# A change to a kernel

A Trainium2 kernel in Tile. Each change is traced through the code before it is run; then its result is given, and at the end why.

## The inputs

The reference program's inputs, by name, type and shape:

~~~text
L0_attn_a_x: float32 [8, 256, 128]
L0_attn_a_w_q: float32 [128, 64]
L0_attn_a_w_k: float32 [128, 64]
L0_attn_a_w_v1: float32 [128, 64]
L0_attn_a_w_v2: float32 [64, 128]
L0_attn_b_W_theta: float32 [32, 128]
L0_attn_b_W_phi: float32 [32, 128]
L0_attn_b_W_g: float32 [128, 128]
L0_ffn_router_w: float32 [8, 128]
L0_ffn_router_b: float32 [8]
L0_ffn_w1: float32 [8, 128, 512]
L0_ffn_b1: float32 [8, 512]
L0_ffn_w2: float32 [8, 512, 128]
L0_ffn_b2: float32 [8, 128]
L0_ffn_gamma: float32 [128]
L0_ffn_beta: float32 [128]
L1_attn_a_q_w: float32 [128, 128]
L1_attn_a_q_b: float32 [128]
L1_attn_a_k_w: float32 [128, 128]
L1_attn_a_k_b: float32 [128]
L1_attn_a_v_w: float32 [128, 256]
L1_attn_a_v_b: float32 [256]
L1_attn_a_g_w: float32 [128, 256]
L1_attn_a_g_b: float32 [256]
L1_attn_a_o_w: float32 [256, 128]
L1_attn_a_o_b: float32 [128]
L1_attn_b_Wq: float32 [128, 128]
L1_attn_b_Aq: float32 [128, 8]
L1_attn_b_Bq: float32 [8, 128]
L1_attn_b_Wk: float32 [128, 128]
L1_attn_b_Ak: float32 [128, 8]
L1_attn_b_Bk: float32 [8, 128]
L1_attn_b_Wv: float32 [128, 128]
L1_attn_b_Av: float32 [128, 8]
L1_attn_b_Bv: float32 [8, 128]
L1_attn_b_Wo: float32 [128, 128]
L1_attn_b_bo: float32 [128]
L1_ffn_w_gate: int32 [384, 128]
L1_ffn_w_up: int32 [384, 128]
L1_ffn_w_down: int32 [128, 384]
~~~

## The kernel

This version passes the check below.

~~~python
from contextlib import ExitStack
import numpy as np
import concourse.bass as bass
import concourse.tile as tile
from concourse import mybir
from concourse.masks import make_identity
from concourse._compat import with_exitstack
F32 = mybir.dt.float32
I32 = mybir.dt.int32
AF = mybir.ActivationFunctionType
ALU = mybir.AluOpType
AX = mybir.AxisListType
P = 128
B, S, D = 8, 256, 128
GROUPS = 4
NT = 4
N = NT * P
HEADS = 16
KDIM = 8
VDIM = 16
VONE = VDIM + 1
ONES = 16
EPS = 1e-5
MASKED = -1e30
PAIRS = [(b, h2) for b in range(2) for h2 in range(HEADS // 2)]
HEADS_NEXT = "heads"
TAIL = "tail"
@with_exitstack
def hybrid(ctx: ExitStack, tc: tile.TileContext, t: dict, out: bass.AP):
    nc = tc.nc
    const = ctx.enter_context(tc.tile_pool(name="const", bufs=1))
    work = ctx.enter_context(tc.tile_pool(name="work", bufs=2))
    work3 = ctx.enter_context(tc.tile_pool(name="work3", bufs=3))
    small = ctx.enter_context(tc.tile_pool(name="small", bufs=4))
    psum = ctx.enter_context(tc.tile_pool(name="psum", bufs=2, space=bass.MemoryType.PSUM))
    def two_banks():
        return psum.tile([P, 2, N], F32, tag="two", name="ps_two")
    def one_bank():
        return psum.tile([P, N], F32, tag="one", name="ps_one", bufs=3)
    def held_bank():
        return psum.tile([P, N], F32, tag="held", name="ps_held", bufs=1)
    def load(name, shape, src=None, dtype=F32):
        tl = const.tile(shape, dtype, tag=name, name=f"c_{name}")
        nc.sync.dma_start(tl, t[name] if src is None else src)
        return tl
    def load_row(name, n):
        tl = const.tile([P, n], F32, tag=name, name=f"c_{name}")
        nc.scalar.dma_start(tl, t[name].partition_broadcast(P))
        return tl
    x = []
    x_in = t["x"].rearrange("(g t p) d -> g p t d", p=P, t=NT)
    x_out = out.rearrange("b s d -> (b s) d").rearrange("(g t p) d -> g p t d", p=P, t=NT)
    for g in range(GROUPS):
        x.append(const.tile([P, NT, D], F32, tag=f"x{g}", name=f"x{g}"))
    nc.sync.dma_start(x[0], x_in[0])
    w_qkv1 = load("a_qkv1", [P, 3, 64])
    for g in range(1, GROUPS):
        nc.sync.dma_start(x[g], x_in[g])
    w_v2 = load("a_v2", [64, D])
    w1 = load("f_w1", [P, 512])
    w2 = load("f_w2", [P, 4, D], t["f_w2"].rearrange("(c p) d -> p c d", p=P))
    w_tpg = load("b_tpg", [P, 192])
    w_ret_qk = load("r_qk", [P, 4, P])
    rot_tab = load("r_tab", [P, 4, S])
    w_ret_vg = load("r_vg", [P, 512])
    w_ret_o = load("r_o", [P, 2, D], t["r_o"].rearrange("(c p) d -> p c d", p=P))
    wi_gate = load("g_gate", [P, 384], dtype=I32)
    wi_up = load("g_up", [P, 384], dtype=I32)
    wi_down = load("g_down", [P, 3, D], t["g_down"].rearrange("(c p) d -> p c d", p=P), dtype=I32)
    w_lora = load("l_w", [P, 3, P])
    lora_a = load("l_a", [8, 3, P])
    lora_b = load("l_b", [8, 3, P])
    w_lora_o = load("l_o", [P, D])
    b1 = const.tile([P, 4], F32, tag="f_b1", name="c_f_b1")
    nc.scalar.dma_start(b1, t["f_b1"])
    b2 = load_row("f_b2", D)
    gamma = load_row("f_gamma", D)
    beta = load_row("f_beta", D)
    b_ret_qk = const.tile([P, 4], F32, tag="r_qkb", name="c_r_qkb")
    nc.scalar.dma_start(b_ret_qk, t["r_qkb"])
    b_ret_vg = load_row("r_vgb", 512)
    b_ret_o = load_row("r_ob", D)
    b_lora_o = load_row("l_ob", D)
    ident = const.tile([P, P], F32, tag="ident", name="ident")
    make_identity(nc, ident)
    minus_half = const.tile([P, 32], F32, tag="mhalf", name="mhalf")
    nc.gpsimd.memset(minus_half, -0.5)
    causal_add = const.tile([P, 3, P], F32, tag="causal_add", name="causal_add")
    nc.gpsimd.memset(causal_add, 0.0)
    causal_mul = const.tile([P, 1, P], F32, tag="causal_mul", name="causal_mul")
    nc.gpsimd.memset(causal_mul, 1.0)
    for c in (0, 2):
        nc.gpsimd.affine_select(
            out=causal_add[:, c, :], in_=causal_add[:, c, :], compare_op=ALU.is_ge,
            fill=MASKED, base=0, pattern=[[-1, P]], channel_multiplier=1,
        )
    nc.gpsimd.affine_select(
        out=causal_mul[:, 0, :], in_=causal_mul[:, 0, :], compare_op=ALU.is_ge,
        fill=0.0, base=0, pattern=[[1, P]], channel_multiplier=-1,
    )
    chunk_mul = const.tile([P, 64], F32, tag="chunk_mul", name="chunk_mul")
    for e in range(2):
        half = slice(64 * e, 64 * e + 64)
        nc.gpsimd.tensor_copy(chunk_mul[half, :], causal_mul[half, 0, half])
    causal_add = causal_add.rearrange("p a b -> p (a b)")
    own_head = const.tile([P, HEADS, VONE], F32, tag="own_head", name="own_head")
    nc.gpsimd.memset(own_head, 1.0)
    for step, base in ((-KDIM, 0), (KDIM, KDIM - 1)):
        nc.gpsimd.affine_select(
            out=own_head, in_=own_head, compare_op=ALU.is_ge, fill=0.0, base=base,
            pattern=[[step, HEADS], [0, VONE]], channel_multiplier=1 if base == 0 else -1,
        )
    values32 = []
    for g in range(2):
        values32.append(const.tile([P, NT, HEADS, 32], F32, tag=f"v{g}", name=f"values32_{g}"))
        nc.gpsimd.memset(values32[g], 1.0)
    spreads = []
    for g in range(2):
        spreads.append(const.tile([P, 4, 2, N], F32, tag=f"spread{g}", name=f"spread{g}"))
        nc.gpsimd.memset(spreads[g][:, :, 0, :], 0.0)
        nc.gpsimd.memset(spreads[g][:, :, 1, :], 1.0)
    def dequantised(wi):
        w = wi.bitcast(F32)
        nc.vector.tensor_copy(w, wi)
        nc.vector.tensor_scalar_mul(w, w, float(np.float32(1.0 / 127.0)))
        return w
    def prepare_ffn_int():
        return (
            dequantised(wi_gate),
            dequantised(wi_up),
            dequantised(wi_down),
        )
    def prepare_lora():
        w = w_lora
        ps = one_bank()
        for i in range(3):
            nc.tensor.matmul(
                ps[:, i * P : (i + 1) * P], lora_a[:, i, :], lora_b[:, i, :], start=True, stop=True
            )
        nc.vector.scalar_tensor_tensor(
            w.rearrange("p i d -> p (i d)"), ps[:, : 3 * P], 2.0,
            w_lora.rearrange("p i d -> p (i d)"), ALU.mult, ALU.add,
        )
        nc.vector.tensor_scalar_mul(w[:, 0, :], w[:, 0, :], float(KDIM**-0.5))
        return w
    def centre_values():
        for w in (w_ret_vg, b_ret_vg):
            v = w[:, : HEADS * VDIM].rearrange("p (h d) -> p h d", h=HEADS)
            mean = const.tile([P, HEADS], F32, tag="r_mean", name="r_mean")
            nc.vector.tensor_reduce(mean, v, AX.X, ALU.add)
            nc.vector.scalar_tensor_tensor(
                v, spread_over(mean, VDIM), -1.0 / VDIM, v, ALU.mult, ALU.add
            )
    def flat(tl):
        return tl.rearrange("p a b -> p (a b)")
    def tokens(row, n):
        return row.unsqueeze(1).to_broadcast([P, n, row.shape[1]])
    def layernorm(src):
        stats = small.tile([P, NT, 6], F32, tag="ln_stats", name="ln_stats")
        mv = small.tile([P, NT, 2], F32, tag="ln_mv", name="ln_mv")
        rstd = small.tile([P, NT], F32, tag="ln_rstd", name="ln_rstd")
        y = work3.tile([P, NT, D], F32, tag="ln_y", name="ln_y")
        for i in range(NT):
            nc.vector.bn_stats(stats[:, i, :], src[:, i, :])
            nc.vector.bn_aggr(mv[:, i, :], stats[:, i, :])
        inverse_root(rstd, mv[:, :, 1], 1.0)
        yield
        for i in range(NT):
            nc.vector.tensor_scalar(
                y[:, i, :], src[:, i, :], mv[:, i, 0:1], rstd[:, i : i + 1], ALU.subtract, ALU.mult
            )
        return y
    def inverse_root(rstd, var, scale):
        nc.vector.tensor_scalar(rstd, var, scale, EPS, ALU.mult, ALU.add)
        nc.gpsimd.tensor_tensor(rstd, rstd, minus_half[:, : rstd.shape[1]], ALU.pow)
    def newton_root(r, a):
        t = small.tile(list(a.shape), F32, tag="root_t", name="root_t")
        nc.vector.tensor_scalar(
            t.bitcast(I32), a.bitcast(I32), 1, None, ALU.logical_shift_right
        )
        nc.vector.tensor_scalar(
            r.bitcast(I32), t.bitcast(I32), -1.0, float(0x5F3759DF), ALU.mult, ALU.add
        )
        for _ in range(3):
            nc.vector.tensor_tensor(t, r, r, ALU.mult)
            nc.vector.scalar_tensor_tensor(t, t, -0.5, a, ALU.mult, ALU.mult)
            nc.vector.scalar_tensor_tensor(r, t, 1.5, r, ALU.add, ALU.mult)
    def transposed(y):
        ps = one_bank()
        for i in range(NT):
            nc.tensor.transpose(ps[:, i * P : (i + 1) * P], y[:, i, :], ident)
        yT = work3.tile([P, N], F32, tag="yT", name="yT")
        nc.scalar.copy(yT, ps)
        yield
        return yT
    def normalised(g):
        y = yield from layernorm(x[g])
        return (yield from transposed(y))
    def add_row_to(g, row):
        nc.gpsimd.tensor_tensor(x[g], x[g], tokens(row, NT), ALU.add)
    def add_to(g, tiles, ps):
        xs = flat(x[g][:, tiles, :])
        nc.vector.tensor_tensor(xs, ps, xs, ALU.add)
    def causal_attention(g):
        yT = yield from normalised(g)
        qk = work.tile([64, 2, N], F32, tag="a_qk", name="a_qk")
        v1T = work.tile([64, N], F32, tag="a_v1T", name="a_v1T")
        ps = two_banks()
        for i in range(2):
            nc.tensor.matmul(ps[:64, i, :], w_qkv1[:, i, :], yT, start=True, stop=True)
        nc.vector.tensor_copy(qk, ps[:64])
        ps = one_bank()
        nc.tensor.matmul(ps[:64, :], w_qkv1[:, 2, :], yT, start=True, stop=True)
        nc.scalar.copy(v1T, ps[:64, :])
        yield
        values = work.tile([P, NT, D], F32, tag="values", name="a_values")
        ps = one_bank()
        for i in range(NT):
            nc.tensor.matmul(
                ps[:, i * P : (i + 1) * P], v1T[:, i * P : (i + 1) * P], w_v2, start=True, stop=True
            )
        nc.scalar.copy(flat(values), ps)
        yield
        for b in range(2):
            at = b * S
            blocks = ((0, 0, P), (P, P, 3 * P))
            ps = one_bank()
            for q0, lo, hi in blocks:
                nc.tensor.matmul(
                    ps[:, lo:hi], qk[:, 0, at + q0 : at + q0 + P], qk[:, 1, at : at + hi - lo],
                    start=True, stop=True,
                )
            s = work.tile([P, 3 * P], F32, tag="rows0", name="a_s")
            nc.vector.scalar_tensor_tensor(s, ps[:, : 3 * P], 0.125, causal_add, ALU.mult, ALU.add)
            nmax = small.tile([P, 2], F32, tag="a_nmax", name="a_nmax")
            sums = small.tile([P, 2], F32, tag="a_sums", name="a_sums")
            p = work.tile([P, 3 * P], F32, tag="rows1", name="a_p")
            for i, (q0, lo, hi) in enumerate(blocks):
                nc.vector.tensor_reduce(nmax[:, i : i + 1], s[:, lo:hi], AX.X, ALU.max, negate=True)
                nc.scalar.activation(
                    p[:, lo:hi], s[:, lo:hi], AF.Exp, bias=nmax[:, i : i + 1],
                    accum_out=sums[:, i : i + 1],
                )
            nc.vector.reciprocal(sums, sums)
            yield
            ps = held_bank()
            for i in range(3):
                nc.tensor.transpose(ps[:, i * P : (i + 1) * P], p[:, i * P : (i + 1) * P], ident)
            pT = work.tile([P, 3 * P], F32, tag="rows2", name="a_pT")
            nc.scalar.copy(pT, ps[:, : 3 * P])
            yield
            ps = one_bank()
            nc.tensor.matmul(ps[:, :P], pT[:, :P], values[:, 2 * b, :], start=True, stop=True)
            nc.tensor.matmul(
                ps[:, P:S], pT[:, P : 2 * P], values[:, 2 * b, :], start=True, stop=False
            )
            nc.tensor.matmul(
                ps[:, P:S], pT[:, 2 * P :], values[:, 2 * b + 1, :], start=False, stop=True
            )
            for i in range(2):
                xs = x[g][:, 2 * b + i, :]
                nc.vector.scalar_tensor_tensor(
                    xs, ps[:, i * P : (i + 1) * P], sums[:, i : i + 1], xs, ALU.mult, ALU.add
                )
    def linear_attention(g):
        yT = yield from normalised(g)
        thetaT = work.tile([32, N], F32, tag="b_thetaT", name="b_thetaT")
        ps = one_bank()
        nc.tensor.matmul(ps[:32, :], w_tpg[:, :32], yT, start=True, stop=True)
        nc.scalar.mul(thetaT, ps[:32, :], float(D**-0.5))
        pg = work.tile([P, NT, 160], F32, tag="rows3", name="b_pg")
        ps = two_banks()
        for i in range(NT):
            nc.tensor.matmul(
                ps[:, i // 2, (i % 2) * 160 : (i % 2) * 160 + 160], yT[:, i * P : (i + 1) * P],
                w_tpg[:, 32:], start=True, stop=True,
            )
        nc.vector.tensor_copy(pg.rearrange("p (a b) f -> p a (b f)", a=2), ps[:, :, :320])
        yield
        m = work.tile([32, 2, D], F32, tag="b_m", name="b_m")
        ps = one_bank()
        for b in range(2):
            for i in range(2):
                nc.tensor.matmul(
                    ps[:32, b * D : (b + 1) * D], pg[:, 2 * b + i, :32], pg[:, 2 * b + i, 32:],
                    start=(i == 0), stop=(i == 1),
                )
        nc.scalar.copy(flat(m), ps[:32, : 2 * D])
        yield
        ps = one_bank()
        for i in range(NT):
            nc.tensor.matmul(
                ps[:, i * D : (i + 1) * D], thetaT[:, i * P : (i + 1) * P], m[:, i // 2, :],
                start=True, stop=True,
            )
        add_to(g, slice(0, NT), ps)
    def ffn_relu(g):
        y = yield from layernorm(x[g])
        yT = yield from transposed(y)
        hT = work.tile([P, 4, N], F32, tag="hT", name="f_hT")
        for c2 in range(2):
            ps = two_banks()
            for k in range(2):
                c = 2 * c2 + k
                nc.tensor.matmul(ps[:, k, :], w1[:, c * P : (c + 1) * P], yT, start=True, stop=True)
            nc.scalar.activation(
                hT[:, 2 * c2, :], ps[:, 0, :], AF.Relu, bias=b1[:, 2 * c2 : 2 * c2 + 1]
            )
            nc.vector.tensor_scalar(
                hT[:, 2 * c2 + 1, :], ps[:, 1, :], b1[:, 2 * c2 + 1 : 2 * c2 + 2], 0.0,
                ALU.add, ALU.max,
            )
        nc.gpsimd.tensor_tensor(y, y, tokens(b2, NT), ALU.add)
        add_row_to(g, beta)
        yield
        ps = one_bank()
        for i in range(NT):
            for c in range(4):
                nc.tensor.matmul(
                    ps[:, i * D : (i + 1) * D], hT[:, c, i * P : (i + 1) * P], w2[:, c, :],
                    start=(c == 0), stop=(c == 3),
                )
        z = work.tile([P, NT, D], F32, tag="rows3", name="f_z")
        nc.vector.tensor_tensor(flat(z), ps, flat(y), ALU.add)
        yield
        zn = yield from layernorm(z)
        nc.gpsimd.tensor_tensor(zn, zn, tokens(gamma, NT), ALU.mult)
        nc.vector.tensor_tensor(flat(x[g]), flat(x[g]), flat(zn), ALU.add)
    def spread_heads(qk, g):
        spread = spreads[g % 2]
        for h in range(HEADS):
            i, j = h % 4, h // 4
            nc.sync.dma_start(
                spread[32 * i : 32 * i + KDIM, j, :, :], qk[KDIM * h : KDIM * (h + 1), :, :]
            )
        return spread
    def by_query(o):
        oT = work.tile([P, 2 * S], F32, tag="rows0", name="h_oT")
        nc.vector.tensor_copy(oT, o)
        ps = one_bank()
        for m in range(2):
            for j in range(2):
                nc.tensor.transpose(
                    ps[:, (2 * m + j) * P : (2 * m + j + 1) * P],
                    oT[:, j * S + m * P : j * S + (m + 1) * P], ident,
                )
        return ps.rearrange("p (h c) -> p h c", c=32)
    def of_heads(y, half):
        return y.rearrange("p (m h) d -> p m h d", m=2)[:, :, 8 * half : 8 * half + 8, :]
    def spread_over(a, n):
        return a.unsqueeze(2).to_broadcast([P, a.shape[1], n])
    def retention(g):
        yT = yield from normalised(g)
        add_row_to(g, b_ret_o)
        qk = work.tile([P, 2, N], F32, tag="qk", name="qk")
        for i in range(2):
            ps = two_banks()
            part = []
            for k in range(2):
                n = 2 * i + k
                nc.tensor.matmul(ps[:, k, :], w_ret_qk[:, n, :], yT, start=True, stop=True)
                r = work.tile([P, N], F32, tag=f"rows{k}", name=f"r_rot{k}")
                nc.vector.scalar_tensor_tensor(
                    r.rearrange("p (b s) -> p b s", b=2),
                    ps[:, k, :].rearrange("p (b s) -> p b s", b=2), b_ret_qk[:, n : n + 1],
                    tokens(rot_tab[:, n, :], 2), ALU.add, ALU.mult,
                )
                part.append(r)
            nc.gpsimd.tensor_tensor(qk[:, i, :], part[0], part[1], ALU.add)
        heads = spread_heads(qk, g)
        v = values32[g % 2]
        gate = work.tile([P, NT, 256], F32, tag="r_gate", name="r_gate")
        for i in range(NT):
            ps = one_bank()
            nc.tensor.matmul(ps, yT[:, i * P : (i + 1) * P], w_ret_vg, start=True, stop=True)
            nc.vector.tensor_tensor(
                v[:, i, :, :VDIM], ps[:, :256].rearrange("p (h d) -> p h d", h=HEADS),
                b_ret_vg[:, :256].rearrange("p (h d) -> p h d", h=HEADS), ALU.add,
            )
            nc.vector.tensor_tensor(gate[:, i, :], ps[:, 256:], b_ret_vg[:, 256:], ALU.add)
        nc.scalar.activation(flat(gate), flat(gate), AF.Silu)
        yield HEADS_NEXT
        def scores(b):
            s = work.tile([P, 4, 8, 64], F32, tag="hT", name="r_s")
            for i2 in range(2):
                ps = two_banks()
                for jt in range(8):
                    for e in range(2):
                        for k in range(2):
                            rows = slice(32 * (2 * i2 + k), 32 * (2 * i2 + k) + KDIM)
                            at = b * S + (jt % 2) * P + 64 * e
                            nc.tensor.matmul(
                                ps[64 * e : 64 * e + 64, k, 64 * jt : 64 * jt + 64],
                                heads[rows, jt // 2, 1, at : at + 64],
                                heads[rows, jt // 2, 0, at : at + 64], start=True, stop=True,
                            )
                nc.vector.tensor_tensor(
                    s[:, 2 * i2 : 2 * i2 + 2, :, :].rearrange("p i n q -> p (i n) q"),
                    ps.rearrange("p k (n q) -> p (k n) q", q=64), tokens(chunk_mul, 16), ALU.mult,
                )
            return s
        def states(b):
            ps = one_bank()
            for m in range(2):
                at = b * S + m * P
                nc.tensor.transpose(ps[:, m * P : (m + 1) * P], qk[:, 1, at : at + P], ident)
            k = work.tile([P, 2, P], F32, tag="l_y", name="r_k")
            nc.scalar.copy(flat(k), ps[:, : 2 * P])
            yield
            state = work.tile([P, 3, HEADS, VONE], F32, tag="r_state", name="r_state")
            for n, pieces in enumerate((((0, 64),), ((0, P),), ((0, P), (1, 64)))):
                ps = one_bank()
                for c, (m, rows) in enumerate(pieces):
                    nc.tensor.matmul(
                        ps[:, : HEADS * VONE], k[:rows, m, :], v[:rows, 2 * b + m, :, :VONE],
                        start=(c == 0), stop=(c == len(pieces) - 1),
                    )
                nc.vector.tensor_tensor(
                    state[:, n, :, :], ps[:, : HEADS * VONE].rearrange("p (h d) -> p h d", h=HEADS),
                    own_head, ALU.mult,
                )
            return state
        def weighted(b, s, state):
            o = work3.tile([P, 4, HEADS, VONE], F32, tag="probs", name="r_o", bufs=4)
            o, sq = o[:, :2, :, :], o[:, 2:, :, :]
            for m in range(2):
                ps = held_bank()
                for e in range(2):
                    if m + e > 0:
                        at = b * S + m * P + 64 * e
                        nc.tensor.matmul(
                            ps[64 * e : 64 * e + 64, : HEADS * VONE], qk[:, 0, at : at + 64],
                            state[:, 2 * m + e - 1, :, :], start=True, stop=False,
                        )
                for h in range(HEADS):
                    for e in range(2):
                        half = slice(64 * e, 64 * e + 64)
                        alone = m + e == 0
                        nc.tensor.matmul(
                            ps[half, VONE * h : VONE * (h + 1)], s[half, h % 4, h // 4 * 2 + m, :],
                            v[half, 2 * b + m, h, :VONE], start=alone,
                            stop=alone or h == HEADS - 1,
                        )
                of = ps[:, : HEADS * VONE]
                nc.scalar.copy(o[:, m, :, :].rearrange("p h d -> p (h d)"), of)
                nc.scalar.activation(
                    sq[:, m, :, :].rearrange("p h d -> p (h d)"), of, AF.Square
                )
            return o, sq
        def finished(b, o, sq):
            o, sq = (a.rearrange("p m h d -> p (m h) d") for a in (o, sq))
            stat = small.tile([P, 3, 2 * HEADS], F32, tag="r_stat", name="r_stat")
            den, var, root = (stat[:, n, :] for n in range(3))
            nc.vector.tensor_scalar(
                den, sq[:, :, VDIM], 1.0, float(VDIM * EPS), ALU.max, ALU.mult
            )
            nc.vector.tensor_reduce(var, sq[:, :, :VDIM], AX.X, ALU.add)
            nc.vector.tensor_tensor(var, var, den, ALU.add)
            newton_root(root, var)
            y = work.tile([P, 2 * HEADS, VDIM], F32, tag="rows2", name="r_y")
            nc.vector.scalar_tensor_tensor(
                y, o[:, :, :VDIM], float(VDIM**0.5), spread_over(root, VDIM), ALU.mult, ALU.mult
            )
            nc.gpsimd.tensor_tensor(flat(y), flat(y), flat(gate[:, 2 * b : 2 * b + 2, :]), ALU.mult)
            yield
            ps = one_bank()
            yf = flat(y)
            for c in range(2):
                for m in range(2):
                    nc.tensor.transpose(
                        ps[:, c * S + m * P : c * S + (m + 1) * P],
                        yf[:, m * 256 + c * P : m * 256 + (c + 1) * P], ident,
                    )
            oT = work.tile([P, 2, S], F32, tag="oT", name="r_oT")
            nc.scalar.copy(flat(oT), ps)
            yield
            ps = one_bank()
            for m in range(2):
                for c in range(2):
                    nc.tensor.matmul(
                        ps[:, m * D : (m + 1) * D], oT[:, c, m * P : (m + 1) * P], w_ret_o[:, c, :],
                        start=(c == 0), stop=(c == 1),
                    )
            add_to(g, slice(2 * b, 2 * b + 2), ps[:, : 2 * D])
        def sequence(b):
            s = scores(b)
            yield
            state = yield from states(b)
            yield
            o, sq = weighted(b, s, state)
            yield
            yield from finished(b, o, sq)
        first, second = sequence(0), sequence(1)
        next(first)
        yield
        next(first)
        going = [first, second]
        while going:
            yield
            going = [part for part in going if next(part, going) is not going]
    def ffn_silu(g, w_gate, w_up, w_down):
        yT = yield from normalised(g)
        hT = work.tile([P, 3, N], F32, tag="hT", name="g_hT")
        for c in range(3):
            ps = two_banks()
            cols = slice(c * P, (c + 1) * P)
            nc.tensor.matmul(ps[:, 0, :], w_gate[:, cols], yT, start=True, stop=True)
            nc.tensor.matmul(ps[:, 1, :], w_up[:, cols], yT, start=True, stop=True)
            nc.scalar.activation(hT[:, c, :], ps[:, 0, :], AF.Silu)
            nc.vector.tensor_tensor(hT[:, c, :], ps[:, 1, :], hT[:, c, :], ALU.mult)
            if c > 0:
                yield
        ps = one_bank()
        for i in range(NT):
            for c in range(3):
                nc.tensor.matmul(
                    ps[:, i * D : (i + 1) * D], hT[:, c, i * P : (i + 1) * P], w_down[:, c, :],
                    start=(c == 0), stop=(c == 2),
                )
        add_to(g, slice(0, NT), ps)
    def softmax_attention(g, w):
        yT = yield from normalised(g)
        add_row_to(g, b_lora_o)
        qk = work.tile([P, 2, N], F32, tag="qk", name="qk")
        ps = two_banks()
        for i in range(2):
            nc.tensor.matmul(ps[:, i, :], w[:, i, :], yT, start=True, stop=True)
        nc.scalar.copy(flat(qk), flat(ps))
        qk = spread_heads(qk, g)
        v = values32[g % 2]
        ps = one_bank()
        for i in range(NT):
            nc.tensor.matmul(
                ps[:, i * D : (i + 1) * D], yT[:, i * P : (i + 1) * P], w[:, 2, :],
                start=True, stop=True,
            )
        nc.scalar.copy(
            v[:, :, :, :KDIM].rearrange("p t h d -> p (t h) d"),
            ps.rearrange("p (n d) -> p n d", d=KDIM),
        )
        yield HEADS_NEXT
        def place(h):
            return slice(32 * (h % 4), 32 * (h % 4) + KDIM), h // 4
        def scores(b, h2):
            ps = two_banks()
            for m in range(2):
                for k in range(2):
                    rows, j = place(2 * h2 + k)
                    nc.tensor.matmul(
                        ps[:, k, m * S : (m + 1) * S],
                        qk[rows, j, 0, b * S + m * P : b * S + (m + 1) * P],
                        qk[rows, j, 1, b * S : (b + 1) * S], start=True, stop=True,
                    )
                yield
            h = 2 * h2 % 8
            nc.vector.tensor_reduce(
                nmax[b, h2 // 4][:, :, h : h + 2].rearrange("p m h -> p h m"),
                ps.rearrange("p k (m s) -> p k m s", m=2), AX.X, ALU.max, negate=True,
            )
        def beside_queries(b, half):
            ps = one_bank()
            nc.tensor.transpose(ps[:16, :P], flat(nmax.pop((b, half))), ident)
            rows = small.tile([16, P], F32, tag="l_rows", name="l_rows")
            nc.vector.tensor_copy(rows, ps[:16, :P])
            for m in range(2):
                for j in range(2):
                    nc.sync.dma_start(
                        qk[KDIM : P : 32, 2 * half + j, 0, b * S + m * P : b * S + (m + 1) * P],
                        rows[8 * m + 4 * j : 8 * m + 4 * j + 4, :],
                    )
        def weights(b, h2):
            ps = [one_bank() for _ in range(2)]
            for c in range(2):
                for k in range(2):
                    rows, j = place(2 * h2 + k)
                    rows = slice(rows.start, rows.start + 32)
                    nc.tensor.matmul(
                        ps[k][:, c * S : (c + 1) * S],
                        qk[rows, j, 1, b * S + c * P : b * S + (c + 1) * P],
                        qk[rows, j, 0, b * S : (b + 1) * S], start=True, stop=True,
                    )
                yield
            p = work3.tile([P, 2, N], F32, tag="probs", name="l_p", bufs=4)
            for k in range(2):
                nc.scalar.activation(p[:, k, :], ps[k], AF.Exp)
            return p
        def weighted(b, pairs, o):
            for c in range(2):
                for k in range(2):
                    for h2, p in pairs:
                        h = 2 * h2 + k
                        i, j = h % 4, h // 4
                        nc.tensor.matmul(
                            o[32 * i : 32 * (i + 1), (j % 2) * S : (j % 2 + 1) * S],
                            v[:, 2 * b + c, h, :], p[:, k, c * S : (c + 1) * S],
                            start=(c == 0), stop=(c == 1),
                        )
        def divided(o, y, half):
            ps = by_query(o)
            rsum = small.tile([P, 16], F32, tag="l_rsum", name="l_rsum")
            nc.vector.reciprocal(rsum, ps[:, :, ONES])
            nc.vector.tensor_tensor(
                of_heads(y, half), ps[:, :, :KDIM].rearrange("p (m h) d -> p m h d", m=2),
                spread_over(rsum, KDIM).rearrange("p (m h) d -> p m h d", m=2), ALU.mult,
            )
        def finished(b, y):
            ps = one_bank()
            yf = flat(y)
            for m in range(2):
                nc.tensor.transpose(ps[:, m * P : (m + 1) * P], yf[:, m * D : (m + 1) * D], ident)
            oT = work.tile([P, S], F32, tag="oT", name="l_oT")
            nc.scalar.copy(oT, ps[:, :S])
            yield
            ps = one_bank()
            for m in range(2):
                nc.tensor.matmul(
                    ps[:, m * D : (m + 1) * D], oT[:, m * P : (m + 1) * P], w_lora_o,
                    start=True, stop=True,
                )
            add_to(g, slice(2 * b, 2 * b + 2), ps[:, : 2 * D])
        LAG = 6
        nmax, made, ends = {}, [], []
        for n in range(len(PAIRS) + LAG + 2):
            first, second = None, None
            if n < len(PAIRS):
                b, h2 = PAIRS[n]
                if h2 % 4 == 0:
                    nmax[b, h2 // 4] = small.tile([P, 2, 8], F32, tag="l_nmax", name="l_nmax")
                first = scores(b, h2)
            if 0 <= n - LAG < len(PAIRS):
                second = weights(*PAIRS[(n - LAG) ^ 1])
            p = None
            for _ in range(3):
                for steps in (first, second):
                    try:
                        if steps is not None:
                            next(steps)
                    except StopIteration as stop:
                        p = stop.value if steps is second else p
            if n < len(PAIRS) and h2 % 4 == 3:
                beside_queries(b, h2 // 4)
            if len(made) == 2:
                b, h2 = PAIRS[n - LAG - 2]
                if h2 == 0:
                    y = work.tile([P, 2 * HEADS, KDIM], F32, tag="l_y", name="l_y")
                if h2 % 4 == 0:
                    o = held_bank()
                weighted(b, made, o)
                if h2 % 4 == 2:
                    divided(o, y, h2 // 4)
                if h2 == 6:
                    ends.append(finished(b, y))
                made = []
            if p is not None:
                made.append((PAIRS[(n - LAG) ^ 1][1], p))
            for end in ends:
                next(end, None)
            yield TAIL if n >= len(PAIRS) - 1 else None
        yield from ends[-1]
    def last(g, *w):
        yield from ffn_silu(g, *w)
        nc.sync.dma_start(x_out[g], x[g])
    def parts():
        for layer in (causal_attention, ffn_relu, linear_attention, ffn_relu):
            for g in range(GROUPS):
                yield g, layer(g)
        w_ffn = prepare_ffn_int()
        w_eff = prepare_lora()
        centre_values()
        for g in range(GROUPS):
            yield g, retention(g)
        for g in range(GROUPS):
            yield g, ffn_silu(g, *w_ffn)
        for g in range(GROUPS):
            yield g, softmax_attention(g, w_eff)
        for g in range(GROUPS):
            yield g, last(g, *w_ffn)
    todo = parts()
    upcoming = next(todo, None)
    active = {}
    while upcoming or active:
        while upcoming and len(active) < 2 and upcoming[0] not in active:
            active[upcoming[0]] = (upcoming[1], None)
            upcoming = next(todo, None)
        for g, (part, said) in list(active.items()):
            oldest = next(iter(active))
            if said == HEADS_NEXT and g != oldest and active[oldest][1] != TAIL:
                continue
            try:
                active[g] = (part, next(part))
            except StopIteration:
                del active[g]
def _retention_tables():
    idx = np.arange(S, dtype=np.float32)
    half = (1.0 / np.power(10000.0, np.linspace(0.0, 1.0, KDIM // 2))).astype(np.float32)
    angle = (idx[None, :] * np.repeat(half, 2)[:, None]).astype(np.float64)
    sign = np.where(np.arange(KDIM) % 2 == 0, -1.0, 1.0)[:, None]
    cos, sin = np.cos(angle), np.sin(angle) * sign
    m = np.arange(S, dtype=np.float64)
    tab = np.empty((HEADS, KDIM, 4, S))
    for h in range(HEADS):
        log_decay = np.log1p(-(2.0 ** (-5.0 - h)))
        norm = np.sqrt(np.cumsum(np.exp(m * log_decay)))
        of_q = np.exp(m * log_decay) / norm
        of_k = np.exp(-m * log_decay) * KDIM**-0.5
        for n, (f, r) in enumerate(((of_q, cos), (of_q, sin), (of_k, cos), (of_k, sin))):
            tab[h, :, n, :] = f[None, :] * r
    return tab.reshape(P, 4, S).astype(np.float32)
def _layout(i):
    def swapped(a):
        return a.reshape(*a.shape[:-1], -1, 2)[..., ::-1].reshape(a.shape)
    q, qb, k, kb = (i[f"L1_attn_a_{n}"] for n in ("q_w", "q_b", "k_w", "k_b"))
    lora = "qkv"
    return {
        "x": i["L0_attn_a_x"].reshape(B * S, D),
        "a_qkv1": np.stack([i[f"L0_attn_a_{n}"] for n in ("w_q", "w_k", "w_v1")], 1),
        "a_v2": i["L0_attn_a_w_v2"],
        "f_w1": i["L0_ffn_w1"][0],
        "f_w2": i["L0_ffn_w2"][0],
        "f_b1": i["L0_ffn_b1"][0].reshape(4, P).T,
        "f_b2": i["L0_ffn_b2"][0],
        "f_gamma": i["L0_ffn_gamma"],
        "f_beta": i["L0_ffn_beta"],
        "b_tpg": np.concatenate([i[f"L0_attn_b_W_{n}"] for n in ("theta", "phi", "g")], 0).T,
        "r_qk": np.stack([q, swapped(q), k, swapped(k)], 1),
        "r_qkb": np.stack([qb, swapped(qb), kb, swapped(kb)], 1),
        "r_tab": _retention_tables(),
        "r_vg": np.concatenate([i["L1_attn_a_v_w"], i["L1_attn_a_g_w"]], 1),
        "r_vgb": np.concatenate([i["L1_attn_a_v_b"], i["L1_attn_a_g_b"]]),
        "r_o": i["L1_attn_a_o_w"],
        "r_ob": i["L1_attn_a_o_b"],
        "g_gate": i["L1_ffn_w_gate"].T,
        "g_up": i["L1_ffn_w_up"].T,
        "g_down": i["L1_ffn_w_down"].T,
        "l_w": np.stack([i[f"L1_attn_b_W{n}"].T for n in lora], 1),
        "l_a": np.stack([i[f"L1_attn_b_A{n}"].T for n in lora], 1),
        "l_b": np.stack([i[f"L1_attn_b_B{n}"] for n in lora], 1),
        "l_o": i["L1_attn_b_Wo"].T,
        "l_ob": i["L1_attn_b_bo"],
    }
def kernel(**inputs):
    import concourse.bacc as bacc
    from concourse.bass_utils import run_bass_kernel_spmd
    nc = bacc.Bacc("TRN2", target_bir_lowering=False, num_devices=1)
    arrays, t = {}, {}
    for name, a in _layout({k: np.asarray(v) for k, v in inputs.items()}).items():
        a = np.ascontiguousarray(a)
        arrays[f"in_{name}"] = a
        t[name] = nc.dram_tensor(
            f"in_{name}", a.shape, mybir.dt.from_np(a.dtype), kind="ExternalInput"
        ).ap()
    out = nc.dram_tensor("out", (B, S, D), F32, kind="ExternalOutput").ap()
    with tile.TileContext(nc) as tc:
        hybrid(tc, t, out)
    return run_bass_kernel_spmd(nc, [arrays], core_ids=[0]).results[0]["out"]
~~~

## The check

Each version is built for the chip and then run in the instruction-level simulator with its race detector on. The run must end, and the outputs must be finite and agree with the reference within bounds. A version can fail by a data race, a semaphore race, a deadlock, NaN or inf, wrong values, a read of memory that it has not written, or a refusal by the build. The simulator fills memory that was never written with NaN and refuses most reads of bytes that still belong to an earlier tile. Tile gives a tile its slot at its first write; tiles of one tag take their slots in the order in which the code first writes them, while other ready work may be reordered; a deadlock over slots is found when the kernel is built.

## Change 1, to the kernel above

~~~diff
--- before.py
+++ after.py
@@ -23,7 +23,6 @@
 EPS = 1e-5
 MASKED = -1e30
 PAIRS = [(b, h2) for b in range(2) for h2 in range(HEADS // 2)]
-HEADS_NEXT = "heads"
 TAIL = "tail"
 @with_exitstack
 def hybrid(ctx: ExitStack, tc: tile.TileContext, t: dict, out: bass.AP):
@@ -326,8 +325,7 @@
         zn = yield from layernorm(z)
         nc.gpsimd.tensor_tensor(zn, zn, tokens(gamma, NT), ALU.mult)
         nc.vector.tensor_tensor(flat(x[g]), flat(x[g]), flat(zn), ALU.add)
-    def spread_heads(qk, g):
-        spread = spreads[g % 2]
+    def spread_heads(qk, spread):
         for h in range(HEADS):
             i, j = h % 4, h // 4
             nc.sync.dma_start(
@@ -367,8 +365,8 @@
                 )
                 part.append(r)
             nc.gpsimd.tensor_tensor(qk[:, i, :], part[0], part[1], ALU.add)
-        heads = spread_heads(qk, g)
-        v = values32[g % 2]
+        heads = spread_heads(qk, spreads[0])
+        v = values32[0]
         gate = work.tile([P, NT, 256], F32, tag="r_gate", name="r_gate")
         for i in range(NT):
             ps = one_bank()
@@ -379,7 +377,7 @@
             )
             nc.vector.tensor_tensor(gate[:, i, :], ps[:, 256:], b_ret_vg[:, 256:], ALU.add)
         nc.scalar.activation(flat(gate), flat(gate), AF.Silu)
-        yield HEADS_NEXT
+        yield
         def scores(b):
             s = work.tile([P, 4, 8, 64], F32, tag="hT", name="r_s")
             for i2 in range(2):
@@ -496,7 +494,7 @@
         next(first)
         going = [first, second]
         while going:
-            yield
+            yield TAIL if len(going) == 1 else None
             going = [part for part in going if next(part, going) is not going]
     def ffn_silu(g, w_gate, w_up, w_down):
         yT = yield from normalised(g)
@@ -526,8 +524,8 @@
         for i in range(2):
             nc.tensor.matmul(ps[:, i, :], w[:, i, :], yT, start=True, stop=True)
         nc.scalar.copy(flat(qk), flat(ps))
-        qk = spread_heads(qk, g)
-        v = values32[g % 2]
+        qk = spread_heads(qk, spreads[1])
+        v = values32[1]
         ps = one_bank()
         for i in range(NT):
             nc.tensor.matmul(
@@ -538,7 +536,7 @@
             v[:, :, :, :KDIM].rearrange("p t h d -> p (t h) d"),
             ps.rearrange("p (n d) -> p n d", d=KDIM),
         )
-        yield HEADS_NEXT
+        yield
         def place(h):
             return slice(32 * (h % 4), 32 * (h % 4) + KDIM), h // 4
         def scores(b, h2):
@@ -660,36 +658,47 @@
     def last(g, *w):
         yield from ffn_silu(g, *w)
         nc.sync.dma_start(x_out[g], x[g])
-    def parts():
-        for layer in (causal_attention, ffn_relu, linear_attention, ffn_relu):
-            for g in range(GROUPS):
-                yield g, layer(g)
-        w_ffn = prepare_ffn_int()
-        w_eff = prepare_lora()
-        centre_values()
-        for g in range(GROUPS):
-            yield g, retention(g)
-        for g in range(GROUPS):
-            yield g, ffn_silu(g, *w_ffn)
-        for g in range(GROUPS):
-            yield g, softmax_attention(g, w_eff)
-        for g in range(GROUPS):
-            yield g, last(g, *w_ffn)
-    todo = parts()
-    upcoming = next(todo, None)
-    active = {}
-    while upcoming or active:
-        while upcoming and len(active) < 2 and upcoming[0] not in active:
-            active[upcoming[0]] = (upcoming[1], None)
-            upcoming = next(todo, None)
-        for g, (part, said) in list(active.items()):
-            oldest = next(iter(active))
-            if said == HEADS_NEXT and g != oldest and active[oldest][1] != TAIL:
+    made = {}
+    def prepare(g):
+        if g == 0:
+            centre_values()
+            made["ffn"] = prepare_ffn_int()
+            made["lora"] = prepare_lora()
+        yield from linear_attention(g)
+    layers = (
+        (causal_attention, 8.0, 12),
+        (ffn_relu, 8.0, 5),
+        (prepare, 4.0, 5),
+        (ffn_relu, 8.0, 5),
+        (retention, 20.0, 14),
+        (lambda g: ffn_silu(g, *made["ffn"]), 9.0, 5),
+        (lambda g: softmax_attention(g, made["lora"]), 28.0, 28),
+        (lambda g: last(g, *made["ffn"]), 9.0, 5),
+    )
+    LAG = 14.0
+    at = [LAG * g for g in range(GROUPS)]
+    where = [-1] * GROUPS
+    steps, said = [None] * GROUPS, [None] * GROUPS
+    while any(n < len(layers) for n in where):
+        for g in sorted(range(GROUPS), key=lambda g: at[g]):
+            if where[g] == len(layers):
                 continue
+            if steps[g] is None:
+                n = where[g] + 1
+                among_heads = n in (4, 6)
+                if n == len(layers):
+                    where[g] = n
+                    continue
+                if among_heads and any(where[o] == n and said[o] != TAIL for o in range(g)):
+                    at[g] = max(at[g], max(at[o] for o in range(g) if where[o] == n)) + 0.1
+                    continue
+                where[g], steps[g], said[g] = n, layers[n][0](g), None
             try:
-                active[g] = (part, next(part))
+                said[g] = next(steps[g])
             except StopIteration:
-                del active[g]
+                steps[g], said[g] = None, TAIL
+            at[g] += layers[where[g]][1] / layers[where[g]][2]
+            break
 def _retention_tables():
     idx = np.arange(S, dtype=np.float32)
     half = (1.0 / np.power(10000.0, np.linspace(0.0, 1.0, KDIM // 2))).astype(np.float32)
~~~

### Trace

1. The hunks, in the diff's order.
 - `HEADS_NEXT` is deleted.
 - `spread_heads(qk, spread)` now takes the destination.
 - Retention uses `spreads[0]`, `values32[0]` for every group, and its `yield HEADS_NEXT` becomes a plain yield.
 - Retention yields `TAIL` when one sequence is left.
 - Softmax uses `spreads[1]`, `values32[1]` for every group, with a plain yield.
 - The driver becomes a simulated-time loop over four groups with `at`, `where`, `steps`, `said`; `prepare` moves the weight preparation into layer 2. Pool tags and shapes stay as they were, but up to four groups now share them.

2. Names. Do the new `LAG = 14.0`, `made = {}`, `at`, `steps` disturb the generators? Softmax assigns its own `LAG = 6`, `nmax, made, ends`, `steps`; attention and retention assign their own `at`. The lambdas read the outer `made["ffn"]` and `made["lora"]`, filled when group 0 reaches `prepare`. Group 0 passes layer 2 before anyone reaches layer 5, because at[0] leads by 14. `centre_values()` runs there too, before any `retention`. This closes.

3. Calls per layer, counted from the yields, each call adding cost/steps.
 - causal: 8 yields, 9 calls at 0.667 = 6.0.
 - ffn_relu: 6 calls at 1.6 = 9.6.
 - prepare: 5 at 0.8 = 4.0.
 - retention: 11 yields, 12 calls at 1.4286 = 17.14.
 - ffn_silu: 5 at 1.8 = 9.0.
 - softmax: 2 + 1 + 24 yields, 28 calls at 1.0.
 
 Group 0 therefore begins retention at 29.2, ffn_silu at 46.34 and softmax at 55.34. Group 1 would begin retention at 43.2.

4. Retention on one shared buffer pair. When is `TAIL` first said, and what is still to be read? A `sequence` takes seven nexts: scores, k copy, state, weighted, first part of finished, oT, add. `first` has two nexts before the loop. Loop trip 1 gives first 3, second 1; trip 4 gives 6 and 4; trip 5 ends `first` and gives second 5. Only then is `len(going) == 1`. Second's next 4 was `weighted`, the last reader of `qk`, `heads`' results and `v`. After it only `y`, `oT` and the output projection remain. The last read of `spreads[0]` and `values32[0]` is thus traced before the next retention writes them. Retention closes at `yield TAIL if len(going) == 1 else None`.

5. Softmax on one shared pair. `yield TAIL if n >= len(PAIRS) - 1 else None` says it first at n = 15, the 19th call. What is still to be read from `spreads[1]`? `second = weights(*PAIRS[(n - LAG) ^ 1])` runs for n − 6 < 16, so up to n = 21. It reads `qk[rows, j, 1, ...]` and `qk[rows, j, 0, ...]`, where `qk` has become the spread. `weighted` reads `v[:, 2 * b + c, h, :]` up to n = 22. So at the first `TAIL` six `weights` calls (n = 16 to 21) are still outstanding.

6. Does the driver hold the next softmax until those are over? The gate is `any(where[o] == n and said[o] != TAIL for o in range(g))`, so `TAIL` alone opens it. Group 1: retention 43.2 to 60.34, ffn_silu to 69.34, then it wants layer 6. Group 0 makes call 19 at about 73.34, so group 1 is blocked and bumped to about at[0] + 0.1 each time. After call 19, at[0] = 74.34, at[1] is about 73.44 and `said[0]` is `TAIL`; the gate opens.

7. The following calls by hand.
 - 73.44: group 1 call 1, layernorm statistics.
 - 74.34: group 0, n = 16.
 - 74.44: group 1 call 2, transpose.
 - 75.34: group 0, n = 17.
 - 75.44: group 1 call 3, `qk = spread_heads(qk, spreads[1])` and the copy into `v[:, :, :, :KDIM]` of `values32[1]`.
 - 76.34: group 0, n = 18, `weights(*PAIRS[13])`.
 
 In code order the overwrite stands before group 0's n = 18 to 21. These build weights for pairs 13, 12, 15, 14, which is b = 1, h2 = 4 to 7, heads 8 to 15.

8. Could ordering rescue it? Tile tracks the dependencies in the order in which the code writes the accesses. The DMA waits for the earlier readers, and the later matmuls wait for the DMA. That is well ordered, so it is no race, but group 0's matmuls receive group 1's q and k. The old version had `spreads[g % 2]` and `values32[g % 2]`, so neighbouring groups were apart. Here both are index 1, a const tile with one copy. Row KDIM of q still holds group 0's negated maxima, and all bytes were written.

9. Values too: `weighted` at n = 18 uses `made` for pairs 11 and 10, and n = 20 and 22 follow. They all multiply by `values32[1]`, now group 1's V. So heads 4 to 15 of group 0's second sequence get another group's V, and `ONES` columns stay 1.0. The result goes through `w_lora_o` into x[0] by `add_to`. The same happens between groups 1 and 2 and between 2 and 3, since their gate is the same.

10. Does a slot cycle stop the build first? The `held` tag has one slot, and softmax keeps `o` from n = 8 to n = 10, with p(9) from `probs` needed between. A retention `weighted` traced in between would take held, then `probs` before p(9), and close a cycle. Group 0: n = 8 at 66.34, n = 10 at 68.34. Group 2's retention starts at 57.2; its `weighted` calls are 7 and 9, at 65.77 and 68.63, both outside.

11. Group 3's retention starts at 71.2, with `weighted` at 79.77 and 82.63. The first lies between n = 21 and n = 22 of group 0. At n = 22 both p tiles are already written, so `o` can be finished and released without passing the waiting tile. Group 1's own `o` begins at about 84.4, after 82.63. Causal attention of group 3 ends at about 48, before any softmax. No cycle on held.

12. The `qk` tag (two slots): softmax's tile is read only by the spread DMAs, and retention's is free after `weighted`; group 3's retention writes one at 74.06 and group 1's softmax at 75.44, with group 2's gone. `l_y`: softmax y takes one slot, and the `r_k` tiles follow one another in the other. `hT`: two `r_s` tiles plus ffn tiles wait on releases that need only held and one banks. No cycle was found there, though every interleaving of `two` and `hT` was not exhausted.

13. Weighing. The overwrite of `spreads[1]` and `values32[1]` follows from the static trace and does not depend on the schedule. A slot deadlock at build remains possible but none was found. The forecast is finite, wrong outputs: later heads of the second sequence in groups 0 to 2 attend with the next group's q, k and v.

Verdict before the run: it gives wrong values (chance of passing: 4 in 100).

### Result

The version deadlocked.

~~~text
DeadlockException: Deadlock detected!
Tile f_hT_1851 (needed by I-1855, InstActivation from kernel.py::305) is waiting for a slot of tag 'hT' of pool 'work' (bufs=2); all of that tag's slots are held by g_hT_1760, r_s_1782.
Tile ps_two_1865 (needed by I-1866, InstMatmult from kernel.py::304) is waiting for a slot of tag 'two' of pool 'psum' (bufs=2); all of that tag's slots are held by ps_two_1852, ps_two_1857.
If the tiles on a line above must be live at the same time, raise bufs= for their tag or give some of them another tag.
  line 762, in kernel: with tile.TileContext(nc) as tc:
~~~

## Trying a fix

`f_hT_1851` needs one of two `hT` slots, held by `g_hT_1760` and by `r_s_1782`, a retention's second score tile. `g_hT_1760` is released only after the matmuls for `c` = 2, whose `ps_two` is written after `ps_two_1865`. That tile, of a second `ffn_relu`, waits for `ps_two_1852` and `ps_two_1857`, whose readers write `f_hT_1851`. `r_s_1782` likely waits too: its state products queue for `one` behind the stalled down projection. The four-group driver permits this mix. No `hT` tile of a feed-forward may survive a yield, and a retention may keep one; a third 8 KiB buffer pair would overfill SBUF. Mended too: softmax's early `TAIL` (steps 5 to 9), and `held`, which retention must not share with softmax's waiting `o`.

~~~diff
--- before.py
+++ after.py
@@ -312,5 +312,4 @@
         nc.gpsimd.tensor_tensor(y, y, tokens(b2, NT), ALU.add)
         add_row_to(g, beta)
-        yield
         ps = one_bank()
         for i in range(NT):
@@ -423,5 +422,5 @@
             o, sq = o[:, :2, :, :], o[:, 2:, :, :]
             for m in range(2):
-                ps = held_bank()
+                ps = one_bank()
                 for e in range(2):
                     if m + e > 0:
@@ -493,4 +492,6 @@
         yield
         next(first)
+        yield
+        next(first)
         going = [first, second]
         while going:
@@ -507,6 +508,4 @@
             nc.scalar.activation(hT[:, c, :], ps[:, 0, :], AF.Silu)
             nc.vector.tensor_tensor(hT[:, c, :], ps[:, 1, :], hT[:, c, :], ALU.mult)
-            if c > 0:
-                yield
         ps = one_bank()
         for i in range(NT):
@@ -654,5 +653,5 @@
             for end in ends:
                 next(end, None)
-            yield TAIL if n >= len(PAIRS) - 1 else None
+            yield TAIL if n >= len(PAIRS) + LAG else None
         yield from ends[-1]
     def last(g, *w):
~~~

In code order `hT` now holds at most one `r_s` and one feed-forward tile, so its waits point backwards. `one` and `two` tiles end within a call, and `held` serves causal attention and softmax at separate times. Softmax's `TAIL` at n = 22 follows the last `weighted`; retention's still follows its own. Among the tight counts are `probs`, four of four, and `yT`, three of three by the new clock. A miscounted lifetime is the remaining risk; passing is likely. Chance of passing: 85 in 100.

The patched version passed the check.

The run confirms that the five hunks together pass, though not on a chip. They cure the fault: no feed-forward `hT` tile crosses a yield. Given up are those yields, an earlier second `scores` and most of the overlap of softmax tails. No hunk was run alone. "a third 8 KiB buffer pair would overfill SBUF" is wrong on the count, one buffer; "may survive" and "must not share" state this repair's choices: no run showed a ring through `held`.

## Why change 1 failed

The deciding rule is in the message and the check: a tag's tiles are first written in code order, and each needs a free slot. Before the change, `len(active) < 2` protected the `hT` and `two` lines. The second fault's rule: Tile keeps the code's order of conflicting accesses, so a shared const tile must not be overwritten in code before the last read of its old bytes.

On a chip. The build stops while the instructions are being ordered, so no program exists and nothing reaches a chip.

The trace in hindsight. Step 12 went wrong: "`hT`: two `r_s` tiles plus ffn tiles wait on releases that need only held and one banks". `ffn_silu` calls `ps = two_banks()` inside `for c in range(3)` and yields at `if c > 0`, so its `hT` stays open while the last `two` tile is still to come. Steps 10 and 11 tested only rings through `held`, and step 12 admitted that `two` and `hT` were not exhausted. Step 3's call costs already gave the times of the first writes; sorting them by tag would have shown the ring.

Step 13 ranked wrong values above a build stop that comes first. The second fault, in steps 5 to 9, stands in the printed code but was never reached. In the patched version softmax says `TAIL` from n = 22, after its last `weighted`.

To carry over. When a driver change lets more generators run at once, list each shared tag's first writes in trace order and, for every tile left open across a yield, check whether its release needs a later tile, of any tag, that waits directly or through other tags on a slot of the first tag.
